# A change to a kernel

A Trainium2 kernel in raw Bass. Each change is traced through the code before it is run; then its result is given, and at the end why.

## The inputs

The reference program's inputs, by name, type and shape:

~~~text
x: float32 [6250, 512]
src: int32 [100000]
dst: int32 [100000]
L0_gnn_eps: float32 []
L0_gnn_W1: float32 [512, 1024]
L0_gnn_b1: float32 [1024]
L0_gnn_g1: float32 [1024]
L0_gnn_be1: float32 [1024]
L0_gnn_W2: float32 [1024, 512]
L0_gnn_b2: float32 [512]
L0_gnn_g2: float32 [512]
L0_gnn_be2: float32 [512]
L1_gnn_W: float32 [512, 512]
L1_gnn_b: float32 [512]
L1_gnn_gamma: float32 [512]
L1_gnn_beta: float32 [512]
~~~

## The kernel

This version passes the check below. Parts that the changes do not touch are left out, as marked.

~~~python
import concourse.bass as bass
from concourse import mybir
from contextlib import ExitStack
F32 = mybir.dt.float32
F32R = mybir.dt.float32r
I32 = mybir.dt.int32
ALU = mybir.AluOpType
ACT = mybir.ActivationFunctionType
AX = mybir.AxisListType
BN_EPS = 1e-05
LN_EPS = 1e-05
P = 128
W3_BANK = 5
class Shapes:
    def __init__(self, n, d, e, h):
        self.N, self.D, self.E, self.H = n, d, e, h
        self.NT = max(k for k in range(1, P + 1) if n % (2 * k) == 0 and (n // (2 * k)) % 2 == 1)
        self.TILES = n // self.NT
        self.PAIRS = self.TILES // 2
        self.W = 2 * self.NT
        self.STEP_TILES = max(k for k in range(1, 6) if self.TILES % k == 0)
        mean = e / self.TILES
        self.CHUNKS = -int(-(mean + 3.5 * mean**0.5) // P)
        self.GROUP = self.CHUNKS * P
        self.ALL_GROUPS = -(-e // self.GROUP)
        self.SPLIT = (self.CHUNKS * 7 // 17, max(1, self.CHUNKS * 2 // 17))
        self.EP = max(k for k in range(1, P + 1) if e % k == 0)
        self.EC = e // self.EP
        self.KD = d // P
        self.KH = h // P
    def blocks(self, layer):
        first, whole = self.SPLIT[layer], self.CHUNKS - self.SPLIT[layer]
        return [first, first + -(-whole // 3), first + -(-2 * whole // 3), self.CHUNKS - 1]
    def order(self, layer):
        split, whole = list(range(self.SPLIT[layer])), list(range(self.SPLIT[layer], self.CHUNKS))
        order = whole[:2]
        for n, k in enumerate(whole[2:]):
            order += split[n:n + 1] + [k]
        return order
def sprayed(count):
    most = count // 16 * 16
    return [part for part in ((0, most), (most, count)) if part[0] < part[1]]
class PhaseSemaphores:
    def __init__(self, nc, ctx, label):
        self.nc, self.label, self.sems = nc, label, []
        ctx.callback(self.clear)
    def __call__(self, name):
        self.sems.append(self.nc.alloc_semaphore(f"{self.label}_{name}"))
        return self.sems[-1]
    def clear(self):
        self.nc.clear_and_free_semaphores(self.sems)
        self.nc.all_engine_barrier()
def setup_phase(nc, z, m):
    with ExitStack() as ctx:
        sb = lambda name, shape, dt=F32: ctx.enter_context(nc.sbuf_tensor(name, shape, dt))
# ... lines 56 to 61 left out
        before = sb("before", [z.EP, 2, z.EC])
        counts = sb("counts", [z.EP, z.TILES + 1])
# ... lines 64 to 84 left out
        counted = sem("counted")
        summed = sem("summed")
        FIRST_ACT = 1 + (z.TILES - 1) * 5 // 9
        DVE_TILES, ACT_TILES = range(1, FIRST_ACT), range(FIRST_ACT, z.TILES)
        EDGE_PARTS = 16 * (len(sprayed(z.EP)) + len(sprayed(z.EP - 1)) + 2)
        small = [(m.b1, m.b1_d), (m.g1, m.g1_d), (m.be1, m.be1_d), (m.b2, m.b2_d), (m.g2, m.g2_d),
                 (m.be2, m.be2_d), (m.b3, m.b3_d), (m.g3, m.g3_d), (m.be3, m.be3_d)]
        with nc.Block(name="setup") as block:
            @block.sync
            def _(sp):
                edges = m.dst_d.rearrange("(p c) -> p c", p=z.EP)
                for a, b in sprayed(z.EP):
                    sp.dma_start(dst_i[a:b, :], edges[a:b, :]).then_inc(edges_in, 16)
                full = (z.EP - 1) * z.EC
                after = m.dst_d[1:full + 1].rearrange("(p c) -> p c", p=z.EP - 1)
                sp.wait_ge(filled, 1)
                for a, b in sprayed(z.EP - 1):
                    sp.dma_start(next_i[a:b, :], after[a:b, :]).then_inc(edges_in, 16)
                sp.dma_start(next_i[z.EP - 1:z.EP, 0:z.EC - 1], m.dst_d[full + 1:z.E][None, :]).then_inc(edges_in, 16)
                sp.dma_start(next_i[z.EP - 1:z.EP, z.EC - 1:z.EC], fill[:, 1, 0:1]).then_inc(edges_in, 16)
                for pad, edges, f in ((m.src_pad, m.src_d, 0), (m.dst_pad, m.dst_d, 1)):
                    sp.dma_start(pad[0:z.E].rearrange("(p c) -> p c", p=16), edges.rearrange("(p c) -> p c", p=16)
                                 ).then_inc(copied, 16)
                    sp.dma_start(pad[z.E:z.E + z.GROUP][None, :], fill[:, f, :]).then_inc(copied, 16)
                sp.wait_ge(copied, 64)
            @block.gpsimd
            def _(pool):
                nc.gpsimd.memset(fill[:, 0, :], 0)
                nc.gpsimd.memset(fill[:, 1, :], z.N).then_inc(filled, 1)
                nc.gpsimd.memset(ones_col[:], 1.0)
                nc.gpsimd.memset(m.zeros[:], 0.0)
                nc.gpsimd.memset(m.ones[:], 1.0)
                nc.gpsimd.memset(m.bn_eps[:], BN_EPS)
                nc.gpsimd.memset(m.ln_eps[:], LN_EPS)
                nc.gpsimd.memset(counts[:, 0:1], 0.0)
                nc.gpsimd.memset(starts[:, z.TILES:z.TILES + 1], float(z.E))
                nc.gpsimd.iota(m.column[:], [[1, P]], base=0, channel_multiplier=0,
                               allow_small_or_imprecise_dtypes=True)
                nc.gpsimd.iota(partition[:], [[0, 1]], base=0, channel_multiplier=1,
                               allow_small_or_imprecise_dtypes=True)
                nc.gpsimd.iota(m.tile_base[:], [[z.NT, z.TILES]], base=0, channel_multiplier=0,
                               allow_small_or_imprecise_dtypes=True).then_inc(tables, 1)
            @block.scalar
            def _(act):
                with nc.allow_non_contiguous_dma(reason="vectors to one value a partition"):
                    act.dma_start(eps_in[:], m.eps_d.partition_broadcast(P)).then_inc(small_in, 16)
                    act.dma_start(w1_in[:], m.w1_d.rearrange("(k p) n -> p k n", p=P)).then_inc(w1_loaded, 16)
                    act.dma_start(w2_in[:], m.w2_d.rearrange("(k p) n -> p k n", p=P)).then_inc(w2_loaded, 16)
                    for vec, dram in small:
                        act.dma_start(vec[:], dram.rearrange("(m p) -> p m", p=P)).then_inc(small_in, 16)
                act.wait_ge(w1_loaded, 16)
                nc.scalar.activation(m.w1_hi[:], w1_in[:], ACT.Copy).then_inc(hi_w1, 1)
                act.wait_ge(thresholds_done, 1)
                act.wait_ge(edges_in, EDGE_PARTS)
                for n, j in enumerate(ACT_TILES):
                    if n >= 2:
                        act.wait_ge(signs, n - 1)
                    nc.scalar.activation(side[:, n % 2, :], dst_i[:], ACT.Sign, bias=threshold[0:z.EP, j:j + 1],
                                         accum_out=counts[:, j:j + 1]).then_inc(signs, 1)
                act.wait_ge(w2_loaded, 16)
                nc.scalar.activation(m.w2_hi[:], w2_in[:], ACT.Copy).then_inc(hi_w2, 1)
                act.wait_ge(small_in, 16 * (1 + len(small)))
            @block.vector
            def _(dve):
                step = [0]
                def link(instruction):
                    step[0] += 1
                    instruction.then_inc(dve_step, 1)
                    dve.wait_ge(dve_step, step[0])
                dve.wait_ge(tables, 1)
                nc.vector.tensor_scalar(threshold[:], m.tile_base[:], -1.0, 0.5, ALU.mult,
                                        ALU.add).then_inc(thresholds_done, 1)
                link(nc.vector.tensor_scalar(m.ident[:], m.column[:], partition[:, 0:1], None, ALU.is_equal))
                nc.vector.tensor_copy(m.column_ps, m.column[:, 0:z.NT])
                dve.wait_ge(edges_in, EDGE_PARTS)
                link(nc.vector.tensor_copy(dst_f[:], dst_i[:]))
                for j in DVE_TILES:
                    dve.wait_ge(dve_step, step[0] - (j > DVE_TILES[0]))
                    nc.vector.tensor_scalar(before[:, j % 2, :], dst_f[:], float(j * z.NT), None, ALU.is_lt, ALU.add,
                                            accum_out=counts[:, j:j + 1]).then_inc(dve_step, 1)
                    step[0] += 1
                dve.wait_ge(dve_step, step[0])
                link(nc.vector.tensor_tensor(before[:, 0, :], dst_f[:], next_i[:], ALU.is_gt))
                nc.vector.tensor_reduce(counts[:, z.TILES:z.TILES + 1], before[:, 0, :], AX.X, ALU.add).then_inc(counted, 1)
                dve.wait_ge(summed, 1)
                nc.vector.tensor_scalar(starts[:, FIRST_ACT:z.TILES], m.bank(7)[0:1, FIRST_ACT:z.TILES], -0.5,
                                        0.5 * z.E, ALU.mult, ALU.add)
                link(nc.vector.tensor_copy(starts[:, 0:FIRST_ACT], m.bank(7)[0:1, 0:FIRST_ACT]))
                link(nc.vector.tensor_tensor(sizes[:], starts[:, 1:z.TILES + 1], starts[:, 0:z.TILES], ALU.subtract))
                link(nc.vector.tensor_scalar(sizes[:], sizes[:], float(z.GROUP), None, ALU.is_gt))
                link(nc.vector.tensor_reduce(flags[:, 0:1], sizes[:], AX.X, ALU.max))
                link(nc.vector.tensor_tensor(flags[:, 1:2], flags[:, 0:1], m.bank(7)[0:1, z.TILES:z.TILES + 1], ALU.add))
                link(nc.vector.tensor_scalar(flags[:, 1:2], flags[:, 1:2], 1.0, None, ALU.min))
                link(nc.vector.tensor_scalar(flags[:, 2:3], flags[:, 1:2], -1.0, 1.0, ALU.mult, ALU.add))
                nc.vector.tensor_scalar(m.control[:, 0:z.TILES], starts[:, 0:z.TILES], flags[:, 2:3], None, ALU.mult)
                nc.vector.tensor_scalar(m.control[:, z.TILES:z.TILES + 1], flags[:, 1:2],
                                        float(z.ALL_GROUPS - 1), 1.0, ALU.mult, ALU.add)
                dve.wait_ge(small_in, 16 * (1 + len(small)))
                nc.vector.tensor_scalar(m.self_weight[:], eps_in[:], 1.0, None, ALU.add)
                dve.wait_ge(hi_w1, 1)
                nc.vector.tensor_tensor(m.w1_lo[:], w1_in[:], m.w1_hi[:].bitcast(F32), ALU.subtract)
                dve.wait_ge(hi_w2, 1)
                link(nc.vector.tensor_tensor(m.w2_lo[:], w2_in[:], m.w2_hi[:].bitcast(F32), ALU.subtract))
            @block.tensor
            def _(pe):
                pe.wait_ge(tables, 1)
                pe.wait_ge(counted, 1)
                pe.wait_ge(signs, len(ACT_TILES))
                nc.tensor.matmul(m.bank(7)[0:1, 0:z.TILES + 1], ones_col[0:z.EP, :], counts[:],
                                 start=True, stop=True).then_inc(summed, 1)
def gather_phase(nc, z, m, layer):
    KM = z.KH if layer == 0 else z.KD
    OWN_PARTS = 16 * len(sprayed(z.NT))
    SPLIT = z.SPLIT[layer]
    BLOCKS = z.blocks(layer)
    HALVES = KM // 2
# ... lines 201 to 203 left out
    with ExitStack() as ctx:
        sb = lambda name, shape, dt=F32: ctx.enter_context(nc.sbuf_tensor(f"{name}_{layer}", shape, dt))
# ... lines 206 to 209 left out
        select = [sb(f"select{h}", [P, z.CHUNKS - SPLIT, z.NT]) for h in range(2)]
        select_r = [sb(f"select_r{h}", [P, SPLIT, z.NT], F32R) for h in range(2)]
        src_i = [sb(f"src_i{h}", [P, z.CHUNKS], I32) for h in range(2)]
        dst_i = [sb(f"dst_i{h}", [P, z.CHUNKS], I32) for h in range(2)]
        local = [sb(f"local{h}", [P, z.CHUNKS]) for h in range(2)]
        own = [sb(f"own{h}", [z.NT, z.D]) for h in range(2)]
        sums = [sb(f"sums{h}", [z.NT, z.D]) for h in range(2)]
        sumsT_hi = sb("sumsT_hi", [P, z.KD, z.W], F32R)
        sumsT_lo = sb("sumsT_lo", [P, z.KD, z.W], F32R)
        if layer == 0:
            hidden = sb("hidden", [P, KM, z.W])
            edge_count = [sb(f"edge_count{h}", [P, 2, z.NT]) for h in range(2)]
        index_in = two("index_in")
        local_done = two("local_done")
        select_done = two("select_done")
        gathered = [sem(f"gathered{k}") for k in range(z.CHUNKS)]
        split_hi = sem("split_hi")
        split_lo = sem("split_lo")
        split_used = sem("split_used")
        slots_free = sem("slots_free")
# ... lines 230 to 240 left out
        counted = two("counted")
        waited = sem("waited")
        lone_done = sem("lone_done")
        def agg(h):
            return m.bank(h)[0:z.NT, :]
        turn_ps = m.banks(2, 4)
        prod_ps = m.banks(4, 6)
        count_ps = m.bank(7)
        def tiles(i, h):
            return 2 * i + h
        with nc.Block(name=f"gather{layer}") as block:
            @block.sync
            def _(sp):
                groups = sp.value_load(m.control[0:1, z.TILES:z.TILES + 1], min_val=1, max_val=z.ALL_GROUPS)
                with sp.Fori(0, z.PAIRS) as i:
                    for h in range(2):
                        tile = tiles(i, h)
                        start = sp.value_load(m.control[0:1, bass.ds(tile, 1)], min_val=0, max_val=z.E)
                        with sp.Fori(0, groups) as g:
                            use = i * groups + g
                            sp.wait_ge(scattered[h], use + 1)
                            at = nc.s_assert_within(
                                sp.snap(start + g * z.GROUP), 0, z.E, skip_runtime_bounds_check_because=
                                "start is 0 unless there is but one group, and the groups begin before the last edge")
                            for out, edges in ((src_i[h], m.src_pad), (dst_i[h], m.dst_pad)):
                                sp.dma_start(out[:], edges[bass.ds(at, z.GROUP)].rearrange("(p c) -> p c", p=P)
                                             ).then_inc(index_in[h], 16)
                        sp.wait_ge(sums_done[h], i + 1)
                        for a, b in sprayed(z.NT):
                            sp.dma_start(own[h][a:b, :], table[bass.ds(tile * z.NT + a, b - a), :]).then_inc(own_in[h], 16)
            @block.gpsimd
            def _(pool):
                groups = pool.value_load(m.control[0:1, z.TILES:z.TILES + 1], min_val=1, max_val=z.ALL_GROUPS)
                with pool.Fori(0, z.PAIRS) as i:
                    for h in range(2):
                        with pool.Fori(0, groups) as g:
                            pool.wait_ge(index_in[h], 32 * (i * groups + g) + 32)
                            group = pool.snap(tiles(i, h) * groups + g)
                            for k in range(z.CHUNKS):
                                if k == 0:
                                    pool.wait_ge(split_lo, SPLIT * group + SPLIT)
                                    nc.gpsimd.sem_inc(waited, 1)
                                elif k in BLOCKS:
                                    pool.wait_ge(slots_free, 3 * group + BLOCKS.index(k) + 1)
                                    nc.gpsimd.sem_inc(waited, 1)
                                gather = nc.gpsimd.indirect_dma_start(
                                    rows[:, k, :], None, table, bass.IndirectOffsetOnAxis(ap=src_i[h][:, k:k + 1], axis=0))
                                gather.then_inc(gathered[k], 16)
            @block.vector
            def _(dve):
# ... lines 291 to 300 left out
                def selection(i, h):
                    tile = tiles(i, h)
                    with dve.Fori(0, groups) as g:
                        use = dve.snap(i * groups + g)
                        dve.wait_ge(index_in[h], 32 * use + 32)
                        nc.vector.tensor_scalar(local[h][:], dst_i[h][:], m.tile_base[:, bass.ds(tile, 1)], None,
                                                ALU.subtract).then_inc(local_done[h], 1)
                        dve.wait_ge(local_done[h], use + 1)
                        dve.wait_ge(scattered[h], use + 1)
                        for out, a, b in ((select_r[h], 0, SPLIT), (select[h], SPLIT, z.CHUNKS)):
                            nc.vector.tensor_tensor(
                                out[:], m.column_ps[:, None, :].broadcast_to([P, b - a, z.NT]),
                                local[h][:, a:b, None].broadcast_to([P, b - a, z.NT]), ALU.is_equal
                            ).then_inc(select_done[h], 1)
                        if layer == 0:
                            dve.wait_ge(select_done[h], 2 * use + 2)
                            nc.vector.tensor_reduce(edge_count[h][:, 0, :],
                                                    select_r[h][:].bitcast(F32).rearrange("p k n -> p n k"),
                                                    AX.X, ALU.add)
                            nc.vector.tensor_reduce(edge_count[h][:, 1, :], select[h][:].rearrange("p k n -> p n k"),
                                                    AX.X, ALU.add).then_inc(counted[h], 1)
                def split(i, h):
                    with dve.Fori(0, groups) as g:
                        group = dve.snap(tiles(i, h) * groups + g)
                        for k in range(SPLIT):
                            dve.wait_ge(split_hi, group * SPLIT + k + 1)
                            nc.vector.tensor_tensor(rows_lo[:, k, :], rows[:, k, :], rows_hi[:, k, :].bitcast(F32),
                                                    ALU.subtract).then_inc(split_lo, 1)
                def read_sums(i, h):
                    dve.wait_ge(own_in[h], OWN_PARTS * (i + 1))
                    dve.wait_ge(scattered[h], (i + 1) * groups + 1)
                    dve.wait_ge(turned, i + 1)
                    weight = m.self_weight[0:z.NT, :] if layer == 0 else m.lone[:, bass.ds(tiles(i, h), 1)]
                    nc.vector.scalar_tensor_tensor(sums[h][:], own[h][:], weight, agg(h), ALU.mult,
                                                   ALU.add).then_inc(sums_done[h], 1)
                def low_part(i):
                    dve.wait_ge(product_done, HALVES * i + 1)
                    for b in range(2):
                        dve.wait_ge(hi_done, 2 * i + b + 1)
                        half = slice(b * z.KD // 2, (b + 1) * z.KD // 2)
                        nc.vector.tensor_tensor(
                            sumsT_lo[:, half, :], turn_ps[:, b, 0:z.W * z.KD // 2].rearrange("p (k n) -> p k n", n=z.W),
                            sumsT_hi[:, half, :].bitcast(F32), ALU.subtract).then_inc(lo_done, 1)
                def statistics(i):
                    for k in range(KM):
                        dve.wait_ge(out_done, KM * i + k + 1)
                        from_ = hidden[:, k, :] if layer == 0 else m.h3T[:, k, bass.ds(i * z.W, z.W)]
                        last = nc.vector.bn_stats(stats[:, k, bass.ds(i * 6, 6)], from_)
                    last.then_inc(stats_done, 1)
                selection(0, 0)
                split(0, 0)
                selection(0, 1)
                split(0, 1)
                read_sums(0, 0)
                selection(1, 0)
                read_sums(0, 1)
                split(1, 0)
                with dve.Fori(1, z.PAIRS - 1) as i:
                    selection(i, 1)
                    split(i, 1)
                    read_sums(i, 0)
                    low_part(i - 1)
                    selection(i + 1, 0)
                    read_sums(i, 1)
                    split(i + 1, 0)
                    statistics(i - 1)
                selection(z.PAIRS - 1, 1)
                split(z.PAIRS - 1, 1)
                read_sums(z.PAIRS - 1, 0)
                low_part(z.PAIRS - 2)
                read_sums(z.PAIRS - 1, 1)
                statistics(z.PAIRS - 2)
                low_part(z.PAIRS - 1)
                statistics(z.PAIRS - 1)
            @block.tensor
            def _(pe):
                for h in range(2):
                    nc.tensor.sem_inc(scattered[h], 1)
                nc.tensor.sem_inc(slots_free, 3)
                nc.tensor.sem_inc(split_used, 1)
                nc.tensor.sem_inc(turned, 1)
                nc.tensor.sem_inc(product_done, 1)
                groups = pe.value_load(m.control[0:1, z.TILES:z.TILES + 1], min_val=1, max_val=z.ALL_GROUPS)
                def scatter(i, h):
                    tile = tiles(i, h)
                    pe.wait_ge(sums_done[h], i + 1)
                    nc.tensor.matmul(agg(h)[:, 0:1], m.zeros[:, 0:z.NT], m.ones[:],
                                     start=True, stop=False, skip_group_check=True)
                    if layer == 0:
                        nc.tensor.matmul(count_ps[0:z.NT, bass.ds(tile, 1)], m.zeros[:, 0:z.NT], m.ones[:],
                                         start=True, stop=False, skip_group_check=True)
                    with pe.Fori(0, groups) as g:
                        group = pe.snap(tile * groups + g)
                        pe.wait_ge(select_done[h], 2 * (i * groups + g) + 2)
                        for k in z.order(layer):
                            if k < SPLIT:
                                pe.wait_ge(split_lo, (group + 1) * SPLIT + k + 1)
                                nc.tensor.matmul(agg(h), select_r[h][:, k, :], rows_hi[:, k, :], start=False,
                                                 stop=False, skip_group_check=True)
                                last = nc.tensor.matmul(agg(h), select_r[h][:, k, :], rows_lo[:, k, :], start=False,
                                                        stop=False, skip_group_check=True)
                            else:
                                pe.wait_ge(gathered[k], 16 * group + 16)
                                last = nc.tensor.matmul(agg(h), select[h][:, k - SPLIT, :], rows[:, k, :], start=False,
                                                        stop=k == z.CHUNKS - 1, skip_group_check=True)
                            if k == SPLIT - 1:
                                last.then_inc(split_used, 1)
                            if k > SPLIT and k + 1 in BLOCKS:
                                last.then_inc(slots_free, 1)
                        if layer == 0:
                            pe.wait_ge(counted[h], i * groups + g + 1)
                            for n in range(2):
                                last = nc.tensor.matmul(count_ps[0:z.NT, bass.ds(tile, 1)], edge_count[h][:, n, :],
                                                        m.ones[:], start=False, stop=n == 1, skip_group_check=True)
                        last.then_inc(scattered[h], 1)
                def turn(i):
                    pe.wait_ge(lo_done, 2 * i + 1)
                    for h in range(2):
                        pe.wait_ge(sums_done[h], i + 2)
                    for k in range(z.KD):
                        for h in range(2):
                            at = (k % (z.KD // 2)) * z.W + h * z.NT
                            last = nc.tensor.transpose(turn_ps[:, k // (z.KD // 2), at:at + z.NT],
                                                       sums[h][:, k * P:(k + 1) * P], m.ident[0:z.NT, 0:z.NT])
                    last.then_inc(turned, 1)
                def product(i):
                    pe.wait_ge(lo_done, 2 * i + 3)
                    for b in range(HALVES):
                        pe.wait_ge(product_out, HALVES * i + b + 1)
                        for o in (2 * b, 2 * b + 1):
                            out = prod_ps[:, b % 2, (o % 2) * z.W:(o % 2 + 1) * z.W]
                            parts = [(w, s, k) for k in range(z.KD)
                                     for w, s in ((w_hi, sumsT_hi), (w_hi, sumsT_lo), (w_lo, sumsT_hi))]
                            for n, (w, s, k) in enumerate(parts):
                                last = nc.tensor.matmul(out, w[:, k, o * P:(o + 1) * P], s[:, k, :], start=n == 0,
                                                        stop=n == len(parts) - 1)
                        last.then_inc(product_done, 1)
                scatter(0, 0)
                scatter(0, 1)
                with pe.Fori(1, z.PAIRS) as i:
                    scatter(i, 0)
                    turn(i - 1)
                    scatter(i, 1)
                    product(i - 1)
# ... lines 445 to 447 left out
            def _(act):
                nc.scalar.sem_inc(product_out, 2)
                nc.scalar.sem_inc(stored, 16)
                groups = act.value_load(m.control[0:1, z.TILES:z.TILES + 1], min_val=1, max_val=z.ALL_GROUPS)
                FIRST_BANKS, LAST_BANK = range(HALVES - 1), range(HALVES - 1, HALVES)
                def high_part(i):
                    act.wait_ge(turned, i + 2)
                    act.wait_ge(product_done, HALVES * i + 1)
                    for b in range(2):
                        nc.scalar.activation(
                            sumsT_hi[:, b * z.KD // 2:(b + 1) * z.KD // 2, :],
                            turn_ps[:, b, 0:z.W * z.KD // 2].rearrange("p (k n) -> p k n", n=z.W),
                            ACT.Copy).then_inc(hi_done, 1)
                def split(i, h):
                    with act.Fori(0, groups) as g:
                        split_rows(act.snap(tiles(i, h) * groups + g), range(SPLIT))
                def split_rows(group, chunks):
                    act.wait_ge(split_used, group + 1)
                    for k in chunks:
                        act.wait_ge(gathered[k], 16 * group + 16)
                        nc.scalar.activation(rows_hi[:, k, :], rows[:, k, :], ACT.Copy).then_inc(split_hi, 1)
                def read_product(i, banks):
                    if layer == 0 and 0 in banks:
                        act.wait_ge(stored, 16 * i + 16)
                        act.wait_ge(stats_done, i + 1)
                    for b in banks:
                        act.wait_ge(product_done, HALVES * i + b + 2)
                        for o in (2 * b, 2 * b + 1):
                            from_ = prod_ps[:, b % 2, (o % 2) * z.W:(o % 2 + 1) * z.W]
                            if layer == 0:
                                nc.scalar.activation(hidden[:, o, :], from_, ACT.Identity,
                                                     bias=m.b1[:, o:o + 1]).then_inc(out_done, 1)
                            else:
                                nc.scalar.activation(m.h3T[:, o, bass.ds(i * z.W, z.W)], from_, ACT.Relu,
                                                     bias=m.b3[:, o:o + 1]).then_inc(out_done, 1)
                        act.wait_ge(out_done, KM * i + 2 * b + 2)
                        nc.scalar.sem_inc(product_out, 1)
                    if layer == 0 and HALVES - 1 in banks:
                        act.dma_start(m.hidden_d[bass.ds(i * P, P), :], hidden[:].rearrange("p k n -> p (k n)")).then_inc(stored, 16)
                split(0, 0)
                split(0, 1)
                split(1, 0)
                with act.Fori(1, z.PAIRS - 1) as i:
                    split(i, 1)
                    high_part(i - 1)
                    read_product(i - 1, FIRST_BANKS)
                    split(i + 1, 0)
                    read_product(i - 1, LAST_BANK)
                split(z.PAIRS - 1, 1)
                high_part(z.PAIRS - 2)
                read_product(z.PAIRS - 2, range(HALVES))
                high_part(z.PAIRS - 1)
                read_product(z.PAIRS - 1, range(HALVES))
                if layer == 0:
                    act.wait_ge(stored, 16 * z.PAIRS + 16)
def batch_norm_constants(nc, z, m, dve_sem, act_sem, dve, act, stats, gamma, beta, scale, bias, blocks, tmp):
    if dve is not None:
        for k in range(blocks):
            last = nc.vector.bn_aggr(tmp[:, k, 0:2], stats[:, k, :])
        last.then_inc(dve_sem, 1)
        dve.wait_ge(act_sem, 1)
        nc.vector.reciprocal(scale[:], tmp[:, :, 2]).then_inc(dve_sem, 1)
# ... lines 510 to 519 left out
def hidden_phase(nc, z, m):
    with ExitStack() as ctx:
        sb = lambda name, shape, dt=F32: ctx.enter_context(nc.sbuf_tensor(name, shape, dt))
# ... lines 523 to 537 left out
        def out_ps(q, o):
            return m.bank(2 * q + o // 2)[:, (o % 2) * z.W:(o % 2 + 1) * z.W]
        def in_pairs(engine, first, steady, last):
            first()
            with engine.Fori(0, z.PAIRS // 2) as i:
                steady(2 * i, i, i, 0)
                steady(2 * i + 1, i, i + 1, 1)
            last()
        with nc.Block(name="hidden") as block:
            @block.sync
            def _(sp):
                def load(v, u, q):
                    sp.wait_ge(lo_done[q], u + 1)
                    sp.dma_start(act_f[q][:].rearrange("p k n -> p (k n)"),
                                 m.hidden_d[bass.ds(v * P, P), :]).then_inc(loaded[q], 16)
                with sp.Fori(0, z.PAIRS // 2) as i:
                    load(2 * i, i, 0)
                    load(2 * i + 1, i, 1)
                load(z.PAIRS - 1, z.PAIRS // 2, 0)
            @block.scalar
            def _(act):
                for q in range(2):
                    nc.scalar.sem_inc(product_out[q], 1)
                batch_norm_constants(nc, z, m, bn_dve, bn_act, None, act, m.stats1, m.g1, m.be1, scale, bias, z.KH, tmp)
                def prepare(u, q):
                    act.wait_ge(loaded[q], 16 * u + 16)
                    for k in range(z.KH):
                        last = nc.scalar.activation(act_f[q][:, k, :], act_f[q][:, k, :], ACT.Relu,
                                                    scale=scale[:, k:k + 1], bias=bias[:, k:k + 1])
                    last.then_inc(rectified[q], 1)
                    act.wait_ge(rectified[q], u + 1)
                    act.wait_ge(product_done[q], u + 1)
                    nc.scalar.activation(act_hi[q][:], act_f[q][:], ACT.Copy).then_inc(hi_done[q], 1)
                def read_out(v, u, q):
                    act.wait_ge(product_done[q], u + 2)
                    for o in range(z.KD):
                        nc.scalar.activation(m.h2T[:, o, bass.ds(v * z.W, z.W)], out_ps(q, o), ACT.Identity,
                                             bias=m.b2[:, o:o + 1]).then_inc(out_done[q], 1)
                    act.wait_ge(out_done[q], z.KD * u + z.KD)
                    nc.scalar.sem_inc(product_out[q], 1)
                def steady(v, u, next_u, q):
                    prepare(next_u if q == 0 else next_u, 1 - q)
                    read_out(v, u, q)
                in_pairs(act, lambda: prepare(0, 0), steady,
                         lambda: read_out(z.PAIRS - 1, z.PAIRS // 2, 0))
            @block.vector
            def _(dve):
                for q in range(2):
                    nc.vector.sem_inc(lo_done[q], 1)
                batch_norm_constants(nc, z, m, bn_dve, bn_act, dve, None, m.stats1, m.g1, m.be1, scale, bias, z.KH, tmp)
                def low_part(u, q):
                    dve.wait_ge(hi_done[q], u + 1)
                    nc.vector.tensor_tensor(act_lo[q][:], act_f[q][:], act_hi[q][:].bitcast(F32),
                                            ALU.subtract).then_inc(lo_done[q], 1)
                def statistics(v, u, q):
                    for o in range(z.KD):
                        dve.wait_ge(out_done[q], z.KD * u + o + 1)
                        nc.vector.bn_stats(m.stats2[:, o, bass.ds(v * 6, 6)], m.h2T[:, o, bass.ds(v * z.W, z.W)])
                def steady(v, u, next_u, q):
                    low_part(next_u, 1 - q)
                    statistics(v, u, q)
                in_pairs(dve, lambda: low_part(0, 0), steady,
                         lambda: statistics(z.PAIRS - 1, z.PAIRS // 2, 0))
            @block.tensor
            def _(pe):
                for q in range(2):
                    nc.tensor.sem_inc(product_done[q], 1)
                def product(u, q):
                    pe.wait_ge(lo_done[q], u + 2)
                    pe.wait_ge(product_out[q], u + 1)
                    for o in range(z.KD):
                        parts = [(w, s, k) for k in range(z.KH) for w, s in (
                            (m.w2_hi, act_hi[q]), (m.w2_hi, act_lo[q]), (m.w2_lo, act_hi[q]))]
                        for n, (w, s, k) in enumerate(parts):
                            last = nc.tensor.matmul(out_ps(q, o), w[:, k, o * P:(o + 1) * P], s[:, k, :],
                                                    start=n == 0, stop=n == len(parts) - 1)
                    last.then_inc(product_done[q], 1)
                with pe.Fori(0, z.PAIRS // 2) as i:
                    product(i, 0)
                    product(i, 1)
                product(z.PAIRS // 2, 0)
def rows_phase(nc, z, m, layer):
# ... lines 620 to 623 left out
    U = z.STEP_TILES
    STEPS = z.TILES // U
    SW = U * z.NT
    PARTS = 16 * len(sprayed(z.NT))
    with ExitStack() as ctx:
        sb = lambda name, shape, dt=F32: ctx.enter_context(nc.sbuf_tensor(f"{name}_r{layer}", shape, dt))
# ... lines 630 to 659 left out
        with nc.Block(name=f"rows{layer}") as block:
            @block.sync
            def _(sp):
                for u in range(U):
                    nc.sync.sem_inc(stored[u], PARTS)
                def load(i):
                    for u in range(U):
                        sp.wait_ge(y_done[u], i + 1)
                        for a, b in sprayed(z.NT):
                            sp.dma_start(own[u][a:b, :], table[bass.ds((i * U + u) * z.NT + a, b - a), :]
                                         ).then_inc(own_in[u], 16)
                def store(i):
                    for u in range(U):
                        sp.wait_ge(norm_done[u], i + 2)
                        for a, b in sprayed(z.NT):
                            sp.dma_start(out_d[bass.ds((i * U + u) * z.NT + a, b - a), :], done[u][a:b, :]
                                         ).then_inc(stored[u], 16)
                load(0)
                if layer == 0:
                    sp.dma_start(w3_in[:], m.w3_d.rearrange("(k p) n -> p k n", p=P)).then_inc(w3_loaded, 16)
                load(1)
                with sp.Fori(2, STEPS) as i:
                    load(i)
                    store(i - 2)
                store(STEPS - 2)
                store(STEPS - 1)
                for u in range(U):
                    sp.wait_ge(stored[u], PARTS * (STEPS + 1))
            @block.scalar
            def _(act):
                for u in range(U):
                    nc.scalar.sem_inc(norm_done[u], 1)
                batch_norm_constants(nc, z, m, bn_dve, bn_act, None, act, stats, gamma, beta, scale, bias, z.KD, tmp)
                def features(i):
                    act.wait_ge(all_turned, i + 1)
                    for k in range(z.KD):
                        last = nc.scalar.activation(normed[:, k, :], featT[:, k, bass.ds(i * SW, SW)],
                                                    ACT.Relu if layer == 0 else ACT.Identity,
                                                    scale=scale[:, k:k + 1], bias=bias[:, k:k + 1])
                    last.then_inc(normed_done, 1)
                def rows(i):
                    act.wait_ge(aggr_done, i + 1)
                    nc.scalar.activation(deviation[:], mean_var[:, :, 1], ACT.Sqrt,
                                         bias=m.ln_eps[0:z.NT, 0:1]).then_inc(deviation_done, 1)
                    act.wait_ge(offset_done, i + 1)
                    for u in range(U):
                        act.wait_ge(stored[u], PARTS * (i + 1))
                        nc.scalar.activation(done[u][:], y[u][:], ACT.Identity, scale=inverse[:, u:u + 1],
                                             bias=offset[:, u:u + 1]).then_inc(norm_done[u], 1)
                features(0)
                if layer == 0:
                    for k in range(z.KD):
                        act.wait_ge(w3_turned, k + 1)
                        nc.scalar.activation(m.w3_hi[:, k, :], m.bank(W3_BANK), ACT.Copy).then_inc(w3_hi_done, 1)
                with act.Fori(1, STEPS) as i:
                    features(i)
                    rows(i - 1)
                rows(STEPS - 1)
            @block.tensor
            def _(pe):
                nc.tensor.sem_inc(all_turned, 1)
                def turn(i):
                    pe.wait_ge(normed_done, i + 1)
                    for u in range(U):
                        pe.wait_ge(y_done[u], i + 1)
                        for k in range(z.KD):
                            last = nc.tensor.transpose(m.bank(u)[0:z.NT, k * P:(k + 1) * P],
                                                       normed[:, k, u * z.NT:(u + 1) * z.NT], m.ident[:])
                        last.then_inc(turned[u], 1)
                    pe.wait_ge(turned[U - 1], i + 1)
                    nc.tensor.sem_inc(all_turned, 1)
                turn(0)
                if layer == 0:
                    pe.wait_ge(w3_loaded, 16)
                    for k in range(z.KD):
                        if k:
                            pe.wait_ge(w3_lo_done, k)
                        for o in range(z.KD):
                            last = nc.tensor.transpose(m.bank(W3_BANK)[:, o * P:(o + 1) * P],
                                                       w3_in[:, o, k * P:(k + 1) * P], m.ident[:])
                        last.then_inc(w3_turned, 1)
                with pe.Fori(1, STEPS) as i:
                    turn(i)
            @block.vector
            def _(dve):
                for u in range(U):
                    nc.vector.sem_inc(y_done[u], 1)
                batch_norm_constants(nc, z, m, bn_dve, bn_act, dve, None, stats, gamma, beta, scale, bias, z.KD, tmp)
                def inverses(i):
                    dve.wait_ge(deviation_done, i + 1)
                    nc.vector.reciprocal(inverse[:], deviation[:]).then_inc(inverse_done, 1)
                    dve.wait_ge(inverse_done, i + 1)
                    nc.vector.scalar_tensor_tensor(offset[:], mean_var[:, :, 0], -1.0, inverse[:], ALU.mult,
                                                   ALU.mult).then_inc(offset_done, 1)
                def sums(i, u):
                    dve.wait_ge(own_in[u], PARTS * (i + 1))
                    dve.wait_ge(turned[u], i + 1)
                    dve.wait_ge(norm_done[u], i + 1)
                    nc.vector.scalar_tensor_tensor(y[u][:], own[u][:], times, m.bank(u)[0:z.NT, 0:z.D],
                                                   ALU.mult, ALU.add).then_inc(y_done[u], 1)
                def moments(i, u):
                    dve.wait_ge(y_done[u], i + 2)
                    nc.vector.bn_stats(six[:, u, :], y[u][:]).then_inc(six_done[u], 1)
                def mean_variance(i, u):
                    dve.wait_ge(six_done[u], i + 1)
                    nc.vector.sem_inc(waited, 1)
                    last = nc.vector.bn_aggr(mean_var[:, u, :], six[:, u, :])
                    if u == U - 1:
                        last.then_inc(aggr_done, 1)
                def step(i):
                    for n in range(U + 2):
                        if n < U:
                            sums(i, n)
                        if 0 <= n - 2:
                            mean_variance(i, n - 2)
                        if 0 <= n - 1 < U:
                            moments(i, n - 1)
                step(0)
                if layer == 0:
                    for k in range(z.KD):
                        dve.wait_ge(w3_hi_done, k + 1)
                        nc.vector.tensor_tensor(m.w3_lo[:, k, :], m.bank(W3_BANK), m.w3_hi[:, k, :].bitcast(F32),
                                                ALU.subtract).then_inc(w3_lo_done, 1)
                with dve.Fori(1, STEPS) as i:
                    inverses(i - 1)
                    step(i)
                inverses(STEPS - 1)
class Memory:
    pass
def gnn_kernel(nc, x, src, dst, eps, w1, b1, g1, be1, w2, b2, g2, be2, w3, b3, g3, be3, out):
# ... lines 790 to 793 left out
    m.src_pad = nc.dram_tensor("src_pad", (z.E + z.GROUP,), I32, kind="Internal").ap()
    m.dst_pad = nc.dram_tensor("dst_pad", (z.E + z.GROUP,), I32, kind="Internal").ap()
    m.hidden_d = nc.dram_tensor("hidden_d", (z.PAIRS * P, z.KH * z.W), F32, kind="Internal").ap()
    m.x1_d = nc.dram_tensor("x1_d", (z.N, z.D), F32, kind="Internal").ap()
    with ExitStack() as ctx:
        def sb(name, shape, dt=F32, side="left", scope=ctx):
            return scope.enter_context(nc.sbuf_tensor(name, shape, dt, side=side))
        psum = ctx.enter_context(nc.psum_tensor("psum", [P, 8, 512], F32))
        m.bank = lambda b: psum[:, b, :]
        m.banks = lambda a, b: psum[:, a:b, :]
        m.column_ps = psum[:, 6, 0:z.NT]
        m.column, m.ident = sb("column", [P, P]), sb("ident", [P, P])
        m.self_weight, m.zeros, m.ones = sb("self_weight", [P, 1]), sb("zeros", [P, P]), sb("ones", [P, 1])
        m.tile_base, m.lone = sb("tile_base", [P, z.TILES]), sb("lone", [z.NT, z.TILES])
        m.control = sb("control", [1, z.TILES + 1], I32)
        m.bn_eps, m.ln_eps = sb("bn_eps", [P, 1]), sb("ln_eps", [P, 1])
        m.b1, m.g1, m.be1 = (sb(n, [P, z.KH]) for n in ("b1", "g1", "be1"))
        m.b2, m.g2, m.be2, m.b3, m.g3, m.be3 = (sb(n, [P, z.KD]) for n in ("b2", "g2", "be2", "b3", "g3", "be3"))
        m.stats1 = sb("stats1", [P, z.KH, z.PAIRS * 6])
# ... lines 813 to 831 left out
_INS = ["x", "src", "dst", "L0_gnn_eps", "L0_gnn_W1", "L0_gnn_b1", "L0_gnn_g1", "L0_gnn_be1", "L0_gnn_W2",
        "L0_gnn_b2", "L0_gnn_g2", "L0_gnn_be2", "L1_gnn_W", "L1_gnn_b", "L1_gnn_gamma", "L1_gnn_beta"]
def kernel(**inputs):
# ... lines 835 to 839 left out
    for name in _INS:
# ... lines 841 to 843 left out
        args.append(nc.dram_tensor(f"{name}_in", a.shape, mybir.dt.from_np(a.dtype), kind="ExternalInput").ap())
    args.append(nc.dram_tensor("rows_out", arrays["x_in"].shape, F32, kind="ExternalOutput").ap())
# ... lines 846 to 848 left out
~~~

## The check

Each version is built for the chip and then run in the instruction-level simulator with its race detector on. The run must end, and the outputs must be finite and agree with the reference within bounds. A version can fail by a data race, a semaphore race, a deadlock, NaN or inf, wrong values, a read of memory that it has not written, or a refusal by the build. The simulator fills memory that was never written with NaN and refuses most reads of bytes that still belong to an earlier tile.

## Change 1, to the kernel above

~~~diff
--- before.py
+++ after.py
@@ -3,6 +3,7 @@
 from contextlib import ExitStack
 F32 = mybir.dt.float32
 F32R = mybir.dt.float32r
+BF16 = mybir.dt.bfloat16
 I32 = mybir.dt.int32
 ALU = mybir.AluOpType
 ACT = mybir.ActivationFunctionType
@@ -23,14 +24,15 @@
         self.CHUNKS = -int(-(mean + 3.5 * mean**0.5) // P)
         self.GROUP = self.CHUNKS * P
         self.ALL_GROUPS = -(-e // self.GROUP)
-        self.SPLIT = (self.CHUNKS * 7 // 17, max(1, self.CHUNKS * 2 // 17))
+        self.SPLIT = (self.CHUNKS * 6 // 17, max(1, self.CHUNKS * 2 // 17))
+        self.SLOT_BLOCKS = 4
         self.EP = max(k for k in range(1, P + 1) if e % k == 0)
         self.EC = e // self.EP
         self.KD = d // P
         self.KH = h // P
     def blocks(self, layer):
         first, whole = self.SPLIT[layer], self.CHUNKS - self.SPLIT[layer]
-        return [first, first + -(-whole // 3), first + -(-2 * whole // 3), self.CHUNKS - 1]
+        return [first + -(-whole * b // self.SLOT_BLOCKS) for b in range(self.SLOT_BLOCKS)]
     def order(self, layer):
         split, whole = list(range(self.SPLIT[layer])), list(range(self.SPLIT[layer], self.CHUNKS))
         order = whole[:2]
@@ -218,7 +220,7 @@
         sumsT_lo = sb("sumsT_lo", [P, z.KD, z.W], F32R)
         if layer == 0:
             hidden = sb("hidden", [P, KM, z.W])
-            edge_count = [sb(f"edge_count{h}", [P, 2, z.NT]) for h in range(2)]
+            edge_count = [sb(f"edge_count{h}", [P, 2, z.NT], BF16) for h in range(2)]
         index_in = two("index_in")
         local_done = two("local_done")
         select_done = two("select_done")
@@ -277,11 +279,11 @@
                             pool.wait_ge(index_in[h], 32 * (i * groups + g) + 32)
                             group = pool.snap(tiles(i, h) * groups + g)
                             for k in range(z.CHUNKS):
-                                if k == 0:
+                                if k == 0 and SPLIT:
                                     pool.wait_ge(split_lo, SPLIT * group + SPLIT)
                                     nc.gpsimd.sem_inc(waited, 1)
                                 elif k in BLOCKS:
-                                    pool.wait_ge(slots_free, 3 * group + BLOCKS.index(k) + 1)
+                                    pool.wait_ge(slots_free, z.SLOT_BLOCKS * group + BLOCKS.index(k) + 1)
                                     nc.gpsimd.sem_inc(waited, 1)
                                 gather = nc.gpsimd.indirect_dma_start(
                                     rows[:, k, :], None, table, bass.IndirectOffsetOnAxis(ap=src_i[h][:, k:k + 1], axis=0))
@@ -312,20 +314,19 @@
                                 out[:], m.column_ps[:, None, :].broadcast_to([P, b - a, z.NT]),
                                 local[h][:, a:b, None].broadcast_to([P, b - a, z.NT]), ALU.is_equal
                             ).then_inc(select_done[h], 1)
-                        if layer == 0:
-                            dve.wait_ge(select_done[h], 2 * use + 2)
-                            nc.vector.tensor_reduce(edge_count[h][:, 0, :],
-                                                    select_r[h][:].bitcast(F32).rearrange("p k n -> p n k"),
-                                                    AX.X, ALU.add)
-                            nc.vector.tensor_reduce(edge_count[h][:, 1, :], select[h][:].rearrange("p k n -> p n k"),
-                                                    AX.X, ALU.add).then_inc(counted[h], 1)
-                def split(i, h):
-                    with dve.Fori(0, groups) as g:
-                        group = dve.snap(tiles(i, h) * groups + g)
+                        group = dve.snap(tile * groups + g)
                         for k in range(SPLIT):
                             dve.wait_ge(split_hi, group * SPLIT + k + 1)
                             nc.vector.tensor_tensor(rows_lo[:, k, :], rows[:, k, :], rows_hi[:, k, :].bitcast(F32),
                                                     ALU.subtract).then_inc(split_lo, 1)
+                        if layer == 0:
+                            dve.wait_ge(select_done[h], 2 * use + 2)
+                            with nc.allow_low_precision(reason="counts up to CHUNKS are exact in bfloat16"):
+                                nc.vector.tensor_reduce(edge_count[h][:, 0, :],
+                                                        select_r[h][:].bitcast(F32).rearrange("p k n -> p n k"),
+                                                        AX.X, ALU.add)
+                                nc.vector.tensor_reduce(edge_count[h][:, 1, :], select[h][:].rearrange("p k n -> p n k"),
+                                                        AX.X, ALU.add).then_inc(counted[h], 1)
                 def read_sums(i, h):
                     dve.wait_ge(own_in[h], OWN_PARTS * (i + 1))
                     dve.wait_ge(scattered[h], (i + 1) * groups + 1)
@@ -348,24 +349,18 @@
                         last = nc.vector.bn_stats(stats[:, k, bass.ds(i * 6, 6)], from_)
                     last.then_inc(stats_done, 1)
                 selection(0, 0)
-                split(0, 0)
                 selection(0, 1)
-                split(0, 1)
                 read_sums(0, 0)
+                read_sums(0, 1)
                 selection(1, 0)
-                read_sums(0, 1)
-                split(1, 0)
                 with dve.Fori(1, z.PAIRS - 1) as i:
                     selection(i, 1)
-                    split(i, 1)
                     read_sums(i, 0)
                     low_part(i - 1)
+                    read_sums(i, 1)
                     selection(i + 1, 0)
-                    read_sums(i, 1)
-                    split(i + 1, 0)
                     statistics(i - 1)
                 selection(z.PAIRS - 1, 1)
-                split(z.PAIRS - 1, 1)
                 read_sums(z.PAIRS - 1, 0)
                 low_part(z.PAIRS - 2)
                 read_sums(z.PAIRS - 1, 1)
@@ -376,7 +371,7 @@
             def _(pe):
                 for h in range(2):
                     nc.tensor.sem_inc(scattered[h], 1)
-                nc.tensor.sem_inc(slots_free, 3)
+                nc.tensor.sem_inc(slots_free, z.SLOT_BLOCKS)
                 nc.tensor.sem_inc(split_used, 1)
                 nc.tensor.sem_inc(turned, 1)
                 nc.tensor.sem_inc(product_done, 1)
@@ -384,11 +379,8 @@
                 def scatter(i, h):
                     tile = tiles(i, h)
                     pe.wait_ge(sums_done[h], i + 1)
-                    nc.tensor.matmul(agg(h)[:, 0:1], m.zeros[:, 0:z.NT], m.ones[:],
+                    nc.tensor.matmul(agg(h)[:, 0:1], m.zeros[:, 0:z.NT], m.ones[:, 0:1],
                                      start=True, stop=False, skip_group_check=True)
-                    if layer == 0:
-                        nc.tensor.matmul(count_ps[0:z.NT, bass.ds(tile, 1)], m.zeros[:, 0:z.NT], m.ones[:],
-                                         start=True, stop=False, skip_group_check=True)
                     with pe.Fori(0, groups) as g:
                         group = pe.snap(tile * groups + g)
                         pe.wait_ge(select_done[h], 2 * (i * groups + g) + 2)
@@ -402,16 +394,20 @@
                             else:
                                 pe.wait_ge(gathered[k], 16 * group + 16)
                                 last = nc.tensor.matmul(agg(h), select[h][:, k - SPLIT, :], rows[:, k, :], start=False,
-                                                        stop=k == z.CHUNKS - 1, skip_group_check=True)
+                                                        stop=layer == 0 and k == z.CHUNKS - 1, skip_group_check=True)
                             if k == SPLIT - 1:
                                 last.then_inc(split_used, 1)
-                            if k > SPLIT and k + 1 in BLOCKS:
+                            if k >= SPLIT and (k + 1 in BLOCKS or k + 1 == z.CHUNKS):
                                 last.then_inc(slots_free, 1)
                         if layer == 0:
                             pe.wait_ge(counted[h], i * groups + g + 1)
                             for n in range(2):
                                 last = nc.tensor.matmul(count_ps[0:z.NT, bass.ds(tile, 1)], edge_count[h][:, n, :],
-                                                        m.ones[:], start=False, stop=n == 1, skip_group_check=True)
+                                                        m.ones[:, 0:1], start=False, stop=n == 1,
+                                                        skip_group_check=True)
+                        else:
+                            last = nc.tensor.matmul(agg(h)[:, 0:1], m.zeros[:, 0:z.NT], m.ones[:, 0:1],
+                                                    start=False, stop=True, skip_group_check=True)
                         last.then_inc(scattered[h], 1)
                 def turn(i):
                     pe.wait_ge(lo_done, 2 * i + 1)
@@ -435,6 +431,9 @@
                                 last = nc.tensor.matmul(out, w[:, k, o * P:(o + 1) * P], s[:, k, :], start=n == 0,
                                                         stop=n == len(parts) - 1)
                         last.then_inc(product_done, 1)
+                if layer == 0:
+                    nc.tensor.matmul(count_ps[0:z.NT, 0:z.TILES], m.zeros[:, 0:z.NT], m.ones[:],
+                                     start=True, stop=False, skip_group_check=True)
                 scatter(0, 0)
                 scatter(0, 1)
                 with pe.Fori(1, z.PAIRS) as i:
@@ -803,7 +802,7 @@
         m.banks = lambda a, b: psum[:, a:b, :]
         m.column_ps = psum[:, 6, 0:z.NT]
         m.column, m.ident = sb("column", [P, P]), sb("ident", [P, P])
-        m.self_weight, m.zeros, m.ones = sb("self_weight", [P, 1]), sb("zeros", [P, P]), sb("ones", [P, 1])
+        m.self_weight, m.zeros, m.ones = sb("self_weight", [P, 1]), sb("zeros", [P, P], BF16), sb("ones", [P, z.TILES], BF16)
         m.tile_base, m.lone = sb("tile_base", [P, z.TILES]), sb("lone", [z.NT, z.TILES])
         m.control = sb("control", [1, z.TILES + 1], I32)
         m.bn_eps, m.ln_eps = sb("bn_eps", [P, 1]), sb("ln_eps", [P, 1])
~~~

### Trace

1. The hunks in order.
 - `BF16` is a new name.
 - `SPLIT[0]` goes from 7/17 to 6/17 of CHUNKS; `SLOT_BLOCKS = 4`; `blocks` now gives four starts.
 - `edge_count` becomes BF16.
 - Pool: the wait at k == 0 is conditional on SPLIT; the `slots_free` target is 4*group+index+1.
 - DVE: `split` is merged into `selection`'s group loop, ahead of the count reduction, and the schedule is reordered.
 - PE: the `slots_free` seed is 4; the per-tile zeroing of bank 7 is dropped; the increment condition on `slots_free` changes; layer 1 gets a closing zero matmul; `stop` changes; one matmul zeroes bank 7 in layer 0.
 - `m.zeros` and `m.ones` become BF16, and `m.ones` is TILES wide.

2. Slot blocks. The 17 in the ratio suggests CHUNKS = 17, which is not printed. Layer 0: SPLIT = 6, whole = 11, blocks 6, 9, 12, 15. Layer 1: SPLIT = 2, whole = 15, blocks 2, 6, 10, 14. PE increments after k = 8, 11, 14, 16 in layer 0 and 5, 9, 13, 16 in layer 1: four per group, equal to the seed and the multiplier. k = SPLIT-1 satisfies `k + 1 in BLOCKS` but is excluded by `k >= SPLIT`. Group 0 waits for 1, 2, 3, 4, all seeded. Group 1 at k = 6 waits for 5, reached once group 0 has consumed 6..8; at k = 15 it waits for 8, reached after k = 16. Group 5, block 2 waits for 23 = 4 + 4*4 + 3, the third increment of group 4. Each slot is read before it is refilled. With CHUNKS = 6 the blocks are 2,3,4,5 and 1,3,4,5, still distinct.

3. Does the old multiplier 3 disagree with four old blocks? The old increments came at k+1 equal to blocks 1, 2, 3, three per group, and the last chunk waited for 3*group+4, the first increment of the same group. That was consistent, and the new form drops that tie.

4. Split slots. Pool at k = 0 waits for `SPLIT * group + SPLIT`; PE waits for `(group + 1) * SPLIT + k + 1`. Both imply a seed of SPLIT, whose line is in the omitted DVE part. Group 1 waits for 12, the seed plus group 0's six subtractions. Each follows `split_hi`, so ACT has read the row too. `rows_hi` and `rows_lo` are protected by `split_used`: `order` places split 0..5 after whole 6, 7 in increasing order, nine carriers for six entries, so k = 5 is the last split use.

5. Does merging split into selection make a cycle? Take groups = 1.
 - DVE selection(0,0) needs `split_hi` from ACT split(0,0), which needs gathers and the seeded `split_used`. It closes.
 - selection(0,1): ACT waits for `split_used` >= 2, from PE scatter(0,0), which needs select and `split_lo`, both already produced. Counts follow the split on DVE, and PE asks for them only after all row matmuls, so no cycle.
 - read_sums(0,0) and read_sums(0,1) need both scatters, which need nothing from selection(1,0).
 - selection(1,0): SP loads indices after `scattered[0]` >= 2; ACT split(1,0) wants `split_used` >= 3, from groups 0 and 1.

6. Middle trip i = 1. selection(1,1): ACT split(1,1) needs `split_used` >= 4, from PE scatter(1,0), whose operands selection(1,0) has made. SP reaches (1,1)'s indices after `sums_done[0]` >= 2. read_sums(1,0) wants `turned` >= 2: PE turn(0) follows scatter(1,0) and wants both `sums_done` at 2, given. low_part(0) wants ACT high_part(0), which follows split(1,1) and `turned`. read_sums(1,1) wants scatter(1,1), ready. selection(2,0) now waits on ACT split(2,0), behind read_product(0, FIRST_BANKS). That needs product(0), which needs `lo_done` >= 3, from low_part(0) already run. In layer 0 it also wants `stats_done` >= 1, while the first statistics come later. An initial count must supply it; the seed lies in omitted lines, but this demand is unchanged, and the old split(2,0) also stood before statistics(0) on DVE. At i = 2 it wants 2, given by statistics(0) at the end of trip 1. statistics(0) needs read_product(0, LAST_BANK), which follows split(2,0). No cycle.

7. Last trip. selection(PAIRS-1,1), read_sums(.,0), low_part(PAIRS-2), read_sums(.,1), then statistics: ACT runs split, high_part, read_product in matching order. With several groups, the selection of g = 1 waits for `scattered`, which needs `split_lo` of g = 0; this is now produced inside the same loop, so that case is easier than before. selection(i+1,0) then needs PE past product(i-1), whose low part and free banks are already given.

8. Buffer hazards in selection. `select` and `edge_count` are rewritten only after `scattered[h]` >= use + 1. In layer 0 that increment sits on the second count matmul, after both reads. The reductions still wait for `select_done` >= 2*use+2. The increment on the second reduction covers the first because DVE is a strict FIFO. `src_i` is reloaded after `scattered`, by which PE has seen every gather, directly or through `split_lo`.

9. Bank 7 zeroed once. The matmul writes [NT, TILES] zeros with start=True: bits are cleared over the bank, then set for columns 0..TILES-1. Each tile then adds two products with start=False onto zero. The Trainium skill's PSUM page says a flagless matmul adds where the bit is set, and no later start=True touches bank 7: agg uses 0 and 1, turning 2 and 3, products 4 and 5. Setup put TILES+1 columns in one bank, so the width fits. Data from setup in columns 0..TILES-1 is overwritten in all rows 0..NT-1. PE completes matmuls in program order, so zeroing precedes tile 0.

10. Numbers. Both operands of the zero and count matmuls are BF16, so widths agree. Counts per partition are at most 17, exact in bfloat16; PSUM adds in fp32. The reductions sit in `allow_low_precision`. `ones_col` of setup is separate and remains F32 beside F32 `counts`. Pool memsets fill all of the wider `m.ones` before the setup block ends. Other users of `m.zeros` in omitted lines cannot be judged.

11. Closing matmul in layer 1. k = 16 now carries `slots_free`, so `scattered` goes on a separate matmul: column 0 gets +0 with its bit set. It comes after all agg matmuls, so read_sums sees complete sums. Does stop=False on columns 1.. matter at the read? The PSUM page calls `last_mm` the same as 0x0 with no observable effect, and the group check is skipped explicitly. A second group accumulates on, as desired. In layer 0 the count matmul carries `scattered`, so no instruction takes two increments.

12. Same bank, two engines: scatter(i,h) starts with `sums_done[h]` >= i+1, so DVE has left bank h. Moving read_sums(0,1) earlier puts DVE on bank 1 while PE may be on bank 0. That is clean.

13. Space: `select` gains what `select_r` loses, the split row buffers shrink, and `ones` grows by 2*TILES bytes. No pressure.

14. No fault was found. The riskiest access is the refill of the last whole block, now tied to the increment at `k + 1 == z.CHUNKS` and closed by `z.SLOT_BLOCKS * group + BLOCKS.index(k) + 1`; next is bank 7's shared zeroing, closed by PE order. Residual doubt lies in hidden seeds, in the actual shapes and in the stop flag of layer 1. The forecast is a pass.

Verdict before the run: it passes the check (chance of passing: 82 in 100).

### Result

The version passed the check.

## Why change 1 passed

A near version was refused by the build:

~~~text
ValueError: Not accumulating in float32! This might be a precision bug. Fix or silence `with nc.allow_low_precision(reason=...):`
  line 828, in gnn_kernel: gather_phase(nc, z, m, 0)
  line 291, in gather_phase: @block.vector
  line 352, in _: selection(0, 0)
  line 319, in selection: nc.vector.tensor_reduce(edge_count[h][:, 0, :],
~~~

From that version to this one (the hunks that bear on the fault; 2 others are left out):

~~~diff
--- before.py
+++ after.py
@@ -315,18 +315,17 @@
                                 local[h][:, a:b, None].broadcast_to([P, b - a, z.NT]), ALU.is_equal
                             ).then_inc(select_done[h], 1)
-                        if layer == 0:
-                            dve.wait_ge(select_done[h], 2 * use + 2)
-                            nc.vector.tensor_reduce(edge_count[h][:, 0, :],
-                                                    select_r[h][:].bitcast(F32).rearrange("p k n -> p n k"),
-                                                    AX.X, ALU.add)
-                            nc.vector.tensor_reduce(edge_count[h][:, 1, :], select[h][:].rearrange("p k n -> p n k"),
-                                                    AX.X, ALU.add).then_inc(counted[h], 1)
-                def split(i, h):
-                    with dve.Fori(0, groups) as g:
-                        group = dve.snap(tiles(i, h) * groups + g)
+                        group = dve.snap(tile * groups + g)
                         for k in range(SPLIT):
                             dve.wait_ge(split_hi, group * SPLIT + k + 1)
                             nc.vector.tensor_tensor(rows_lo[:, k, :], rows[:, k, :], rows_hi[:, k, :].bitcast(F32),
                                                     ALU.subtract).then_inc(split_lo, 1)
+                        if layer == 0:
+                            dve.wait_ge(select_done[h], 2 * use + 2)
+                            with nc.allow_low_precision(reason="counts up to CHUNKS are exact in bfloat16"):
+                                nc.vector.tensor_reduce(edge_count[h][:, 0, :],
+                                                        select_r[h][:].bitcast(F32).rearrange("p k n -> p n k"),
+                                                        AX.X, ALU.add)
+                                nc.vector.tensor_reduce(edge_count[h][:, 1, :], select[h][:].rearrange("p k n -> p n k"),
+                                                        AX.X, ALU.add).then_inc(counted[h], 1)
                 def read_sums(i, h):
                     dve.wait_ge(own_in[h], OWN_PARTS * (i + 1))
~~~

The easiest place to break was `edge_count`, which the change makes `BF16` while `nc.vector.tensor_reduce(...)` adds into it. The builder refuses an add reduction whose output is not float32 unless it is silenced. That rule comes from the message: "Not accumulating in float32! ... Fix or silence". The passing version wraps both reductions in `with nc.allow_low_precision(reason="counts up to CHUNKS are exact in bfloat16")`. The near version has the reductions bare, and its traceback names the first, `edge_count[h][:, 0, :]`, reached from `selection(0, 0)`.

The silence is sound. Each entry sums 0/1 selections over fewer than CHUNKS slots. The Vector engine computes in fp32 by its skill page, and bfloat16 holds such small integers exactly. Both count matmul operands are now `BF16`, and PSUM accumulates in fp32.

The hunks also merge `split` into `selection`, reorder the calls, and turn `k > SPLIT` into `k >= SPLIT`. The refused build gave no program, so what these would have done alone is not run. From the code, `k >= SPLIT` matters only where the first whole block holds one chunk. The new `slots_free` count holds because four increments per group match the seed and multiplier `z.SLOT_BLOCKS`.

On a chip. No chip run of this version is shown, and a pass in the simulator leaves that open.

The trace in hindsight. The forecast was right. Step 10 decided it: it named the BF16 operands, the small exact counts and `allow_low_precision`. Step 14 ranked the slot refill and bank 7 as riskiest and left out that refusal.
Step 13 is false: "`ones` grows by 2*TILES bytes". It goes from 4 bytes per partition to 2*TILES, so it grows by 2*TILES - 4, while `zeros` shrinks from 512 to 256 bytes. The space finding stands.
Steps 2, 5, 6, 7, 8, 11 and 12 recount correctly. Steps 4 and 6 rested on seeds in left-out lines, step 2 on a guessed CHUNKS of 17, and step 13 on row buffers declared in left-out lines. The pass settles the doubts about seeds, actual shapes and layer 1's stop flag for this check.

To carry over. When a change narrows the output tile of an add reduction to bfloat16, check that the reduction is built under `allow_low_precision`, and that the largest sum is exact in that dtype.
